# A change to a kernel

A Trainium2 kernel in raw Bass. Each change is traced through the code before it is run; then its result is given, and at the end why.

## The inputs

The reference program's inputs, by name, type and shape:

~~~text
L0_attn_hidden_states: float32 [8, 1024, 256]
L0_attn_norm_w: float32 [256]
L0_attn_norm_b: float32 [256]
L0_attn_in_proj_w: float32 [256, 1024]
L0_attn_conv_w: float32 [512, 4]
L0_attn_conv_b: float32 [512]
L0_attn_x_proj_w: float32 [512, 96]
L0_attn_dt_proj_w: float32 [64, 512]
L0_attn_dt_proj_b: float32 [512]
L0_attn_A_log: float32 [512, 16]
L0_attn_D_param: float32 [512]
L0_attn_out_proj_w: float32 [512, 256]
L0_ffn_w_gate: float32 [704, 256]
L0_ffn_w_up: float32 [704, 256]
L0_ffn_w_down: float32 [256, 704]
~~~

## The kernel

This version passes the check below. Parts that the changes do not touch are left out, as marked.

~~~python
from contextlib import ExitStack
import concourse.bass as bass
from concourse import mybir
ALU = mybir.AluOpType
ACT = mybir.ActivationFunctionType
AX_X = mybir.AxisListType.X
F32 = mybir.dt.float32
BF16 = mybir.dt.bfloat16
I32 = mybir.dt.int32
P = 128
EPS = 1e-5
QBLOCK = 16
MAGIC = 1.5 * 2.0**22
EXPONENT = 0x7F800000
BELOW_ONE = 1.0 - 2.0**-23
KNEE = 2.0**22 * 77.0 / 64.0
ROOT = (0.17 * 2.0**22) ** 0.5
def span(eng, step, first, last, body, base):
    lo = body
    rounds = (last - body - lo) // body
    for i in range(first, lo):
        step(i, base + i)
    with eng.Fori(0, rounds) as it:
        for j in range(body):
            step(lo + j, it * body + (base + lo + j))
    for i in range(lo + rounds * body, last):
        step(i, base + i)
def blocks(ap):
    return ap.rearrange("p (n b) -> p n b", b=QBLOCK)
def spread(ap):
    return ap.unsqueeze(2).to_broadcast([ap.shape[0], ap.shape[1], QBLOCK])
class Alloc:
    def __init__(self, nc, ctx, prefix):
        self.nc, self.ctx, self.prefix = nc, ctx, prefix
    def sb(self, name, shape, dt=F32):
        return self.ctx.enter_context(self.nc.sbuf_tensor(self.prefix + name, shape, dt))
    def ps(self, name, shape, dt=F32):
        return self.ctx.enter_context(self.nc.psum_tensor(self.prefix + "ps_" + name, shape, dt))
    def sem(self, name):
        return self.nc.alloc_semaphore(name=self.prefix + name)
CHUNKS = 4
SLOTS = 16
NCH = 8
NST = 16
TAPS = 4
RANK = 64
QT = 256
RING = 8
class MixerConstants:
    def __init__(self, a, D, DI, XP):
        KD = D // P
# ... lines 52 to 72 left out
def prepare(nc, ctx, block, pst, w_gate, w_up, w_down, ident, wgu, wd, wgu_out, wd_out, stored, const, norm_w,
            norm_b, in_proj_w, conv_w, conv_b, x_proj_w, dt_proj_w, dt_proj_b, A_log, D_param, out_proj_w):
    F, D = w_gate.shape
    RG = 88
    NG = F // RG
    ND = D // P
    KD = -(-F // P)
    LASTK = F - (KD - 1) * P
    DI = conv_w.shape[0]
    a = Alloc(nc, ctx, "prep_")
    raw = [a.sb("gate", [RG, NG * D]), a.sb("up", [RG, NG * D]), a.sb("down", [P, ND * F])]
    xn = [a.sb(f"scaled{w}", r.shape) for w, r in enumerate(raw)]
    e = [a.sb(f"binade{w}", r.shape) for w, r in enumerate(raw)]
# ... lines 86 to 112 left out
    for s in range(ND):
        for k in range(KD):
            c = min(P, F - k * P)
            turns.append((2, raw[2][:, s * F + k * P:s * F + k * P + c], P, c,
                          wd[0:c, k, s * P:(s + 1) * P]))
    @block.sync
    def _(sp):
# ... lines 120 to 140 left out
    def _(pool):
        nc.gpsimd.memset(ident[:, :], 0.0).then_inc(ident_zero, 1)
        pool.wait_ge(ident_zero, 1)
        nc.gpsimd.affine_select(out=ident[:, :], in_=ident[:, :], compare_op=ALU.not_equal, fill=1.0,
                                base=0, pattern=[[-1, P]], channel_multiplier=1).then_inc(ident_done, 1)
        G = nc.gpsimd
        def divide(w):
            pool.wait_ge(scales_done, w + 1)
            G.tensor_tensor(blocks(xn[w][:, :]), blocks(raw[w][:, :]), spread(recip[w][:, :]), ALU.mult)\
             .then_inc(divided, 1)
# ... lines 151 to 153 left out
        def then(ins):
            steps[0] += 1
            ins.then_inc(const_step, 1)
            pool.wait_ge(const_step, steps[0])
# ... lines 158 to 180 left out
    def _(dve):
        steps = [0]
        def then(ins):
            steps[0] += 1
            ins.then_inc(dve_step, 1)
            dve.wait_ge(dve_step, steps[0])
        def block_scales(w):
            m, s, r = amax[w], scale[w], recip[w]
            dve.wait_ge(loaded[w], 16)
            then(nc.vector.tensor_reduce(m[:, :], blocks(raw[w][:, :]), AX_X, ALU.max,
                                         apply_absolute_value=True))
            then(nc.vector.tensor_scalar(s[:, :], m[:, :], 1.0 / 6.0, 1e-12, ALU.mult, ALU.max))
            then(nc.vector.reciprocal(r[:, :], s[:, :]))
            nc.vector.tensor_scalar(r[:, :], r[:, :], BELOW_ONE, None, ALU.mult).then_inc(scales_done, 1)
        def to_grid(w):
            xs, es = xn[w][:, :], e[w][:, :]
            dve.wait_ge(divided, w + 1)
            then(nc.vector.tensor_scalar(es.bitcast(I32), xs.bitcast(I32), EXPONENT, None, ALU.bitwise_and))
            then(nc.vector.tensor_scalar(es, es, 1.0, None, ALU.max))
            then(nc.vector.scalar_tensor_tensor(xs, es, MAGIC, xs, ALU.mult, ALU.add))
            then(nc.vector.scalar_tensor_tensor(xs, es, MAGIC, xs, ALU.mult, ALU.subtract, reverse1=True))
            nc.vector.tensor_tensor(blocks(raw[w][:, :]), blocks(xs), spread(scale[w][:, :]), ALU.mult)\
              .then_inc(quantised, 1)
# ... lines 204 to 207 left out
        dve.wait_ge(ident_done, 1)
        nc.vector.tensor_reduce(red8[:, :], ident[:, :].rearrange("p (n d) -> p d n", d=NCH), AX_X, ALU.add)\
          .then_inc(red8_done, 1)
        to_grid(1)
        to_grid(2)
    @block.tensor
    def _(pe):
        pe.wait_ge(ident_done, 1)
        for n, (w, src, rows, cols, dst) in enumerate(turns):
            pe.wait_ge(quantised, w + 1)
            if n >= 2:
                pe.wait_ge(kept, n - 1)
            nc.tensor.transpose(pst[0:cols, n % 2, 0:rows], src, ident[0:rows, 0:rows]).then_inc(turned, 1)
        pe.wait_ge(alog_sorted, 1)
        pe.wait_ge(kept, len(turns) - 1)
        nc.tensor.transpose(pst[:, len(turns) % 2, 0:DI // NCH], alog_nd[:, :], ident[0:DI // NCH, 0:DI // NCH])\
          .then_inc(alog_turned, 1)
    @block.scalar
    def _(act):
        for n, (w, src, rows, cols, dst) in enumerate(turns):
            if w == 1 and turns[n - 1][0] == 0:
                act.wait_ge(ident_done, 1)
                act.wait_ge(mixer_loaded, mixer_loads)
                nc.scalar.activation(alog_nd[:, :].rearrange("g (n d) -> g n d", d=NCH),
                                     alog[:, :].rearrange("g (d n) -> g n d", d=NCH), ACT.Copy)\
                  .then_inc(alog_sorted, 1)
                for c in range(CHUNKS):
                    nc.scalar.activation(const.d_diag[:, c, :], ident[:, :], ACT.Copy, scale=const.dpar[:, c:c + 1])
                    for t in range(TAPS):
                        nc.scalar.activation(const.conv_diag[:, c, t, :], ident[:, :], ACT.Copy,
                                             scale=const.cw[:, c, t:t + 1])
            act.wait_ge(turned, n + 1)
            nc.scalar.activation(dst, pst[0:cols, n % 2, 0:rows], ACT.Copy).then_inc(kept, 1)
        act.wait_ge(alog_turned, 1)
        nc.scalar.activation(const.aneg[:, :], pst[:, len(turns) % 2, 0:DI // NCH], ACT.Exp).then_inc(alog_exp, 1)
        act.wait_ge(alog_exp, 1)
        nc.scalar.activation(const.aneg[:, :], const.aneg[:, :], ACT.Copy, scale=-1.0)
        act.wait_ge(kept, len(turns))
        act.dma_start(wgu_out, wgu[:, :, :]).then_inc(stored, 16)
        act.dma_start(wd_out[:, 0:KD - 1, :], wd[:, 0:KD - 1, :]).then_inc(stored, 16)
        act.dma_start(wd_out[0:LASTK, KD - 1, :], wd[0:LASTK, KD - 1, :]).then_inc(stored, 16)
    return alog_exp, 1
class FfnSignals:
    def __init__(self, a):
# ... lines 252 to 270 left out
        self.x_turned = a.sem("x_turned")
        self.xT_kept = a.sem("xT_kept")
        self.gate_up_done = a.sem("gate_up_done")
        self.silu_done = a.sem("silu_done")
        self.h_done = a.sem("h_done")
        self.hm_done = a.sem("hm_done")
        self.hs_done = a.sem("hs_done")
        self.hrc_done = a.sem("hrc_done")
        self.hr_done = a.sem("hr_done")
        self.hn_done = a.sem("hn_done")
        self.hk_done = a.sem("hk_done")
        self.hmagic_done = a.sem("hmagic_done")
        self.hround_done = a.sem("hround_done")
        self.hq_done = a.sem("hq_done")
        self.h_turned = a.sem("h_turned")
        self.hT_kept = a.sem("hT_kept")
        self.down_done = a.sem("down_done")
        self.y_done = a.sem("y_done")
        self.y_stored = [a.sem(f"y_stored{r}") for r in range(2)]
def ffn(nc, ctx, block, ps_turned, call, sig, src, dst, ident, wgu, wd,
        prepared=None, stored=None, wgu_in=None, wd_in=None):
    T, D = src.shape[0] // (2 * P), src.shape[1]
    F = wgu.shape[2] // 2
    NX, NH = D // QBLOCK, F // QBLOCK
    KX, KH = D // P, -(-F // P)
    LASTK = F - (KH - 1) * P
    base = call * T
    a = Alloc(nc, ctx, f"ffn{call + 1}_")
    x = a.sb("x", [P, 8, 2, D])
    stats = a.sb("stats", [P, 2, 6])
    mv = a.sb("mv", [P, 2, 2, 2])
    rstd = a.sb("rstd", [P, 2, 2])
    shift = a.sb("shift", [P, 2, 2])
    mhalf = a.sb("minus_half", [P, 2])
    minus = a.sb("minus_one", [P, 2])
    eps = a.sb("eps", [P, 2])
    xn = a.sb("xn", [P, 2, 2 * D])
    xt = a.sb("x_scaled", [P, 2 * D])
    xk = a.sb("x_square", [P, 2 * D], BF16)
    xm = a.sb("x_amax", [P, 2 * NX])
    xs = a.sb("x_scale", [P, 2, 2 * NX])
    xr = a.sb("x_recip", [P, 2 * NX])
    xq = a.sb("xq", [P, 2, 2 * D])
    xT = a.sb("xT", [P, 2, 2 * D])
    sg = a.sb("silu_gate", [P, 2, F])
    h = a.sb("h", [P, 2, 2 * F])
    hn = a.sb("h_scaled", [P, 2, 2 * F])
    hk = a.sb("h_square", [P, 2 * F], BF16)
    hm = a.sb("h_amax", [P, 2 * NH])
    hs = a.sb("h_scale", [P, 4, 2 * NH])
    hr = a.sb("h_recip", [P, 2 * NH])
    hq = a.sb("hq", [P, 2, 2 * F])
    hT = a.sb("hT", [P, 2, KH * P])
    y = a.sb("y", [P, 2, 2, D])
    psG = a.ps("gate_up", [P, 1536])
    psT = ps_turned[:, :, :].rearrange("p a b -> p (a b)")
    psH, psX = psT[:, 0:KH * P], psT[:, KH * P:KH * P + D]
    psD = a.ps("down", [P, 2, D])
    V = nc.vector
    def on(j, i, off):
        return j + off >= 0 and (not isinstance(i, int) or j + off < T)
    def load_count(t, tj):
        return 16 * (t // 8 + 1) if isinstance(t, int) else (t - tj % 8) * 2 + 16
    def store_count(t, tj):
        return 16 * (t // 2 + 1) if isinstance(t, int) else (t - tj % 2) * 8 + 16
    @block.sync
    def _(sp):
        def pair(dram, t):
            return dram[bass.ds(t * (2 * P), 2 * P), :].rearrange("(t p) d -> p t d", p=P)
        def step(j, i):
            if on(j, i, -2):
                sp.wait_ge(sig.y_done, i * 2 - 2)
            if on(j, i, 6):
                sp.dma_start(x[:, (j + 6) % 8, :, :], pair(src, i + (6 - base))).then_inc(sig.x_loaded[(j + 6) % 8], 16)
            if on(j, i, -2):
                sp.dma_start(pair(dst, i - (base + 2)), y[:, j % 2, :, :]).then_inc(sig.y_stored[j % 2], 16)
        step(-6, base - 6)
        step(-5, base - 5)
        if wgu_in is not None:
            sp.dma_start(wgu[:, :, :], wgu_in).then_inc(sig.w_loaded, 16)
            sp.dma_start(wd[:, 0:KH - 1, :], wd_in[:, 0:KH - 1, :]).then_inc(sig.w_loaded, 16)
            sp.dma_start(wd[0:LASTK, KH - 1, :], wd_in[0:LASTK, KH - 1, :]).then_inc(sig.w_loaded, 16)
        span(sp, step, -4, T + 2, 8, base)
        for r in range(2):
            sp.wait_ge(sig.y_stored[r], 16 * (T // 2) * (call + 1))
        if stored is not None:
            sp.wait_ge(stored, 48)
    @block.vector
    def _(dve):
        V.memset(eps[:, :], EPS)
        V.memset(minus[:, :], -1.0)
        V.memset(mhalf[:, :], -0.5).then_inc(sig.const_set, 1)
        def gated(t, j, i):
            dve.wait_ge(sig.silu_done, i * 2 + (t + 1))
            if t == 0 and on(j, i, -2):
                dve.wait_ge(sig.hn_done, i - 1)
            V.tensor_tensor(h[:, j % 2, t * F:(t + 1) * F], sg[:, t, :], psG[:, F:2 * F], ALU.mult)\
             .then_inc(sig.h_done, 1)
        def result(t, j, i):
            dve.wait_ge(sig.down_done, i * 2 + (t - 3))
            if t == 0 and on(j, i, -4):
                dve.wait_ge(sig.y_stored[j % 2], store_count(i - 4, j - 4))
            V.scalar_tensor_tensor(y[:, j % 2, t, :], psD[:, t, :], 0.5, x[:, (j - 2) % 8, t, :],
                                   ALU.mult, ALU.add).then_inc(sig.y_done, 1)
        def step(j, i):
            X1, X2, S, H, L, Y = (on(j, i, off) for off in (1, 2, 4, 0, -1, -2))
            s2, l2 = j % 2, (j - 1) % 2
            if H:
                gated(0, j, i)
            if S:
                dve.wait_ge(sig.x_loaded[(j + 4) % 8], load_count(i + 4, j + 4))
                if on(j, i, 3):
                    dve.wait_ge(sig.mv_done, i + 4)
                for t in range(2):
                    ins = V.bn_stats(stats[:, t, :], x[:, (j + 4) % 8, t, :])
                ins.then_inc(sig.stats_done, 1)
            if X1:
                dve.wait_ge(sig.xk_done, i + 2)
                if S:
                    dve.wait_ge(sig.stats_done, i + 5)
                    if on(j, i, 2):
                        dve.wait_ge(sig.shift_done, i + 3)
                V.scalar_tensor_tensor(xt[:, :], xk[:, :], KNEE, xt[:, :], ALU.add, ALU.add).then_inc(sig.xmagic_done, 1)
            if S:
                if not X1:
                    dve.wait_ge(sig.stats_done, i + 5)
                    if on(j, i, 2):
                        dve.wait_ge(sig.shift_done, i + 3)
                for t in range(2):
                    ins = V.bn_aggr(mv[:, j % 2, t, :], stats[:, t, :])
                ins.then_inc(sig.mv_done, 1)
            if X1:
                dve.wait_ge(sig.xmagic_done, i + 2)
                V.scalar_tensor_tensor(xt[:, :], xk[:, :], KNEE, xt[:, :], ALU.add, ALU.subtract, reverse1=True)\
                 .then_inc(sig.xround_done, 1)
                dve.wait_ge(sig.xround_done, i + 2)
                if on(j, i, -1):
                    dve.wait_ge(sig.x_turned, i * 2)
                V.tensor_tensor(blocks(xq[:, (j + 1) % 2, :]), blocks(xt[:, :]), spread(xs[:, (j + 1) % 2, :]),
                                ALU.mult).then_inc(sig.xq_done, 1)
            if Y:
                result(0, j, i)
            if L:
                dve.wait_ge(sig.hk_done, i)
                V.scalar_tensor_tensor(hn[:, l2, :], hk[:, :], KNEE, hn[:, l2, :], ALU.add, ALU.add)\
                 .then_inc(sig.hmagic_done, 1)
                dve.wait_ge(sig.hmagic_done, i)
                V.scalar_tensor_tensor(hn[:, l2, :], hk[:, :], KNEE, hn[:, l2, :], ALU.add, ALU.subtract, reverse1=True)\
                 .then_inc(sig.hround_done, 1)
            if H:
                gated(1, j, i)
            if X2:
                dve.wait_ge(sig.xn_done, i + 3)
                V.tensor_reduce(xm[:, :], blocks(xn[:, s2, :]), AX_X, ALU.max,
                                apply_absolute_value=True).then_inc(sig.xm_done, 1)
                dve.wait_ge(sig.xm_done, i + 3)
                V.tensor_scalar(xs[:, s2, :], xm[:, :], 1.0 / 6.0, 1e-12, ALU.mult, ALU.max)\
                 .then_inc(sig.xs_done, 1)
# ... lines 429 to 438 left out
                V.reciprocal(hr[:, :], hs[:, j % 4, :]).then_inc(sig.hrc_done, 1)
            if Y:
                result(1, j, i)
            if X2:
                dve.wait_ge(sig.xr_done, i + 3)
                if on(j, i, 1):
                    dve.wait_ge(sig.xq_done, i + 2)
                V.tensor_tensor(blocks(xt[:, :]), blocks(xn[:, s2, :]), spread(xr[:, :]), ALU.mult)\
                 .then_inc(sig.xt_done, 1)
        span(dve, step, -4, T + 2, 8, base)
    @block.gpsimd
    def _(pool):
        G = nc.gpsimd
        def step(j, i):
            if on(j, i, 4):
                m, r, f = mv[:, j % 2, :, :], rstd[:, j % 2, :], shift[:, j % 2, :]
                pool.wait_ge(sig.mv_done, i + 5)
                G.tensor_tensor(m[:, :, 1], m[:, :, 1], eps[:, :], ALU.add).then_inc(sig.var_eps, 1)
                pool.wait_ge(sig.var_eps, i + 5)
                if on(j, i, 2):
                    pool.wait_ge(sig.xn_done, i + 3)
                G.tensor_tensor(r, m[:, :, 1], mhalf[:, :], ALU.pow).then_inc(sig.rstd_done, 1)
                pool.wait_ge(sig.rstd_done, i + 5)
                G.tensor_tensor(f, m[:, :, 0], r, ALU.mult).then_inc(sig.mean_scaled, 1)
                pool.wait_ge(sig.mean_scaled, i + 5)
                G.tensor_tensor(f, f, minus[:, :], ALU.mult).then_inc(sig.shift_done, 1)
            if on(j, i, -1):
                l2 = (j - 1) % 2
                pool.wait_ge(sig.hround_done, i)
                if on(j, i, -3):
                    pool.wait_ge(sig.h_turned, i * 2 - 4)
                G.tensor_tensor(blocks(hq[:, l2, :]), blocks(hn[:, l2, :]), spread(hs[:, (j - 1) % 4, :]),
                                ALU.mult).then_inc(sig.hq_done, 1)
            if on(j, i, 0):
                pool.wait_ge(sig.hr_done, i + 1)
                if on(j, i, -2):
                    pool.wait_ge(sig.hq_done, i - 1)
                G.tensor_tensor(blocks(hn[:, j % 2, :]), blocks(h[:, j % 2, :]), spread(hr[:, :]),
                                ALU.mult).then_inc(sig.hn_done, 1)
        pool.wait_ge(sig.const_set, call + 1)
        span(pool, step, -4, T + 1, 8, base)
    @block.scalar
    def _(act):
        A = nc.scalar
        def keep_h(t, j, i):
            act.wait_ge(sig.h_turned, i * 2 + (t - 3))
            if on(j, i, -3):
                act.wait_ge(sig.down_done, i * 2 + (t - 5))
            A.activation(hT[:, t, 0:(KH - 1) * P], psH[:, 0:(KH - 1) * P], ACT.Copy)
            A.activation(hT[0:LASTK, t, (KH - 1) * P:KH * P],
                         psH[0:LASTK, (KH - 1) * P:KH * P], ACT.Copy).then_inc(sig.hT_kept, 1)
        def keep_x(t, j, i):
            act.wait_ge(sig.x_turned, i * 2 + (t + 3))
            if t == 0 and on(j, i, -1):
                act.wait_ge(sig.gate_up_done, i * 2)
            A.activation(xT[:, (j + 1) % 2, t * D:(t + 1) * D], psX, ACT.Copy).then_inc(sig.xT_kept, 1)
        def silu(t, j, i):
            act.wait_ge(sig.gate_up_done, i * 2 + (t + 1))
            A.activation(sg[:, t, :], psG[:, 0:F], ACT.Silu).then_inc(sig.silu_done, 1)
        def step(j, i):
            if on(j, i, 1):
                act.wait_ge(sig.xt_done, i + 2)
                if on(j, i, 0):
                    act.wait_ge(sig.xround_done, i + 1)
                A.activation(xk[:, :], xt[:, :], ACT.Square, scale=ROOT).then_inc(sig.xk_done, 1)
            if on(j, i, -2):
                keep_h(0, j, i)
            if on(j, i, 0):
                silu(0, j, i)
            if on(j, i, -1):
                act.wait_ge(sig.hn_done, i)
                if on(j, i, -2):
                    act.wait_ge(sig.hround_done, i - 1)
                A.activation(hk[:, :], hn[:, (j - 1) % 2, :], ACT.Square, scale=ROOT).then_inc(sig.hk_done, 1)
            if on(j, i, 3):
                s2 = (j + 3) % 2
                act.wait_ge(sig.shift_done, i + 4)
                if on(j, i, 1):
                    act.wait_ge(sig.xt_done, i + 2)
                for t in range(2):
                    ins = A.activation(xn[:, s2, t * D:(t + 1) * D], x[:, (j + 3) % 8, t, :], ACT.Identity,
                                       bias=shift[:, s2, t:t + 1], scale=rstd[:, s2, t:t + 1])
                ins.then_inc(sig.xn_done, 1)
            if on(j, i, 1):
                keep_x(0, j, i)
            if on(j, i, -2):
                keep_h(1, j, i)
            if on(j, i, 0):
                silu(1, j, i)
            if on(j, i, 1):
                keep_x(1, j, i)
            if on(j, i, 2):
                act.wait_ge(sig.xrc_done, i + 3)
                A.activation(xr[:, :], xr[:, :], ACT.Copy, scale=BELOW_ONE).then_inc(sig.xr_done, 1)
            if on(j, i, 0):
                act.wait_ge(sig.hrc_done, i + 1)
                A.activation(hr[:, :], hr[:, :], ACT.Copy, scale=BELOW_ONE).then_inc(sig.hr_done, 1)
        span(act, step, -3, T + 2, 8, base)
    @block.tensor
    def _(pe):
        M = nc.tensor.matmul
        def gate_up(t, j, i, part):
            if part == 0:
                if j == 0 and t == 0 and wgu_in is not None:
                    pe.wait_ge(sig.w_loaded, 48)
                if j == 0 and t == 0 and prepared is not None:
                    pe.wait_ge(*prepared)
                pe.wait_ge(sig.xT_kept, i * 2 + (t + 1))
                if t == 1 or on(j, i, -1):
                    pe.wait_ge(sig.h_done, i * 2 + t)
            for lo in ((0, 512), (1024,))[part]:
                hi = min(lo + 512, 2 * F)
                for k in range(KX):
                    ins = M(psG[:, lo:hi], xT[:, j % 2, (t * KX + k) * P:(t * KX + k + 1) * P],
                            wgu[:, k, lo:hi], start=(k == 0), stop=(k == KX - 1))
            if part == 1:
                ins.then_inc(sig.gate_up_done, 1)
        def turn_h(t, j, i):
            if t == 0:
                pe.wait_ge(sig.hq_done, i - 1)
            if t == 1 or on(j, i, -3):
                pe.wait_ge(sig.hT_kept, i * 2 + (t - 4))
            if t == 1 and on(j, i, 1):
                pe.wait_ge(sig.xT_kept, i * 2 + 3)
            if t == 0 and on(j, i, 0):
                pe.wait_ge(sig.xT_kept, i * 2 + 2)
            for k in range(KH):
                c = min(P, F - k * P)
                ins = nc.tensor.transpose(psH[0:c, k * P:(k + 1) * P],
                                          hq[:, j % 2, t * F + k * P:t * F + k * P + c], ident[:, :])
            ins.then_inc(sig.h_turned, 1)
        def turn_x(t, j, i):
            if t == 0:
                pe.wait_ge(sig.xq_done, i + 2)
            if t == 1 or on(j, i, 0):
                pe.wait_ge(sig.xT_kept, i * 2 + (t + 2))
            if on(j, i, -2):
                pe.wait_ge(sig.hT_kept, i * 2 + (t - 3))
            for k in range(KX):
                n = t * KX + k
                ins = nc.tensor.transpose(psX[:, k * P:(k + 1) * P], xq[:, (j + 1) % 2, n * P:(n + 1) * P], ident[:, :])
            ins.then_inc(sig.x_turned, 1)
        def down(t, j, i):
            pe.wait_ge(sig.hT_kept, i * 2 + (t - 3))
            if t == 1 or on(j, i, -3):
                pe.wait_ge(sig.y_done, i * 2 + (t - 4))
            for k in range(KH):
                c = min(P, F - k * P)
                ins = M(psD[:, t, 0:D], hT[0:c, t, k * P:(k + 1) * P], wd[0:c, k, :],
                        start=(k == 0), stop=(k == KH - 1))
            ins.then_inc(sig.down_done, 1)
        def step(j, i):
            for t in range(2):
                if on(j, i, 0):
                    gate_up(t, j, i, 0)
                if on(j, i, -2):
                    turn_h(t, j, i)
                if on(j, i, 0):
                    gate_up(t, j, i, 1)
                if on(j, i, -2):
                    down(t, j, i)
                if on(j, i, 1):
                    turn_x(t, j, i)
        span(pe, step, -1, T + 2, 8, base)
JOBS = [(0, "D", 2), (0, "D", 3), (1, "Z", 0), (2, "Z", 1), (7, "O", 0), (8, "T", 0), (9, "O", 1), (10, "P", 0),
        (10, "O", 2), (11, "P", 1), (12, "O", 3), (13, "C", 0), (14, "C", 1), (14, "D", 4), (15, "T", 1),
        (16, "C", 2), (17, "D", 5), (17, "C", 3), (18, "P", 2), (19, "P", 3), (20, "C", 4), (21, "X", 0),
        (21, "C", 5), (22, "C", 6), (24, "C", 7), (25, "T", 2), (25, "Z", 2), (26, "Z", 3), (27, "P", 4),
        (28, "X", 1), (29, "P", 5), (30, "C", 8), (32, "D", 6), (32, "C", 9), (33, "D", 7), (35, "C", 10),
        (35, "C", 11), (36, "T", 3), (36, "Z", 4), (37, "Z", 5), (39, "P", 6), (40, "X", 2), (40, "P", 7),
        (41, "C", 12), (42, "C", 13), (44, "C", 14), (45, "C", 15), (47, "X", 3), (48, "B", 0), (48, "B", 1),
        (49, "D", 0), (49, "D", 1), (50, "B", 2), (50, "B", 3), (55, "Z", 6), (56, "Z", 7)]
PER_BATCH = {"T": 4, "P": 8, "C": 16, "X": 4, "B": 4, "D": 8, "Z": 8, "O": 4}
SILU_SLOTS = {19: 0, 26: 1, 37: 2, 45: 3}
NORM_SLOTS = {3: 0, 8: 1, 16: 2, 26: 3}
LOAD_SLOTS = {0: (0, 1), 10: (2,), 18: (3,)}
LOG, ADD, SCALE = 2, 3, 4
CAST1, REST1, CAST2, CAST3 = 6, 7, 8, 9
SPREAD = 6
RES_SLOT = 40
SPREADS = 8
LATER = (0, 0, 0, 1)
STORE_SLOTS = {slot + 2: k for slot, kind, k in JOBS if kind == "O"}
GATE = 4
LEAD = 2
QUAD = 6
def round_jobs(r, n_batches, full):
    out = []
    for slot, kind, k in JOBS:
        rel = {"O": -1, "Z": 0}.get(kind, 1)
        if kind == "D" and k >= 2:
            rel = 0
        if not full:
            b = r + rel
            if b < 0 or b >= n_batches:
                continue
        out.append((slot, kind, rel, k))
    return out
def mixer(nc, src, dst, ident, B, const):
    N, D = src.shape
    L = N // B
    DI = CHUNKS * P
    XP = const.w_x.shape[2]
    KD = D // P
    SEL = 3 * 32
    with ExitStack() as ctx:
        a = Alloc(nc, ctx, "mix_")
        u = a.sb("u", [P, 2, CHUNKS, L])
        hnT = a.sb("hnT", [P, 2, KD, L])
        xp = a.sb("xp", [XP, 2, L])
        bc = a.sb("bc", [P, 2, 2, L])
        xin = a.sb("xin", [P, CHUNKS, TAPS - 1 + QT])
        xtok = a.sb("x_tokens", [P, 2, 2, D])
        stats = a.sb("stats", [P, 2, 6])
        mv = a.sb("mean_var", [P, 2, 2])
        vtwice = a.sb("var_twice", [P, 2])
        rstd = a.sb("rstd", [P, 2])
        shift = a.sb("shift", [P, 2])
# ... lines 657 to 663 left out
        xres = a.sb("x_residual", [P, 4, 2, D])
        ps_du = a.ps("du", [P, 2, 1024])
        ps_y = a.ps("y", [P, 1024])
        ps_job = a.ps("job", [P, 2, 512])
        delta_dram = nc.dram_tensor("delta_rows", [2, DI, L], F32, kind="Internal").ap()
        S = a.sem
# ... lines 670 to 690 left out
        def rounds(eng, program):
            pairs = (B - 2) // 2
            for r in range(-1, 1):
                program(r, r, False)
            if pairs > 0:
                with eng.Fori(0, pairs) as it:
                    for k in range(2):
                        program(1 + k, it * 2 + (1 + k), True)
            for r in range(1 + 2 * pairs, B + 1):
                program(r, r, False)
        def job_list(r, full):
            before = []
            if r > -1:
                before = [(s, k, rel - 1, n) for s, k, rel, n in round_jobs(r - 1, B, False)]
            mine = round_jobs(r, B, full)
            both = before + mine
            start = len(before)
            assert start % 2 == 0
            return [(s, k, rel, n, (m % 2), both[start + m - 2][1:] if start + m >= 2 else None)
                    for m, (s, k, rel, n) in enumerate(mine)]
        def nth(kind, b, n):
            return b * PER_BATCH[kind] + (n + 1)
        def core(r, full):
            return full or 0 <= r < B
        def ahead(r, R, slot, by):
            return (r, R, slot + by) if slot + by < 64 else (r + 1, R + 1, slot + by - 64)
        def chunk_turn(b, cc):
            return b * 2 + (cc // 2 if cc % 2 == 0 else (cc + 1) // 2)
        def chunk(b, c):
            return b * CHUNKS + (c + 1)
        @block.sync
        def _(sy):
            def load_tokens(b, q, first):
                if not first:
                    sy.wait_ge(made["T"], b * 4 + (q - 1))
                sy.dma_start(xtok[:, q % 2, :, :],
                             src[bass.ds(b * L + q * QT, QT), :].rearrange("(t p) d -> p t d", p=P))\
                  .then_inc(x_in[q % 2], 16)
            def restack(r, c, s):
                sy.wait_ge([cast1, cast2, cast3][s], chunk(r, c))
                for q in range(4):
                    sy.dma_start(stack[32 * s:32 * s + 32, c % 2, q, :], parts[32 * q:32 * q + 32, s, :])\
                      .then_inc(stacked[c % 2], 16)
            def keep_delta(b, par, c):
                sy.wait_ge(delta_done, chunk(b, c))
                sy.dma_start(delta_dram[par, c * P:(c + 1) * P, :], delta[:, :]).then_inc(delta_kept, 16)
            def spread_delta(r, R, slot):
                c, s = divmod(slot, SLOTS)
                n = R * 64 + (slot + 1)
                if s == 0:
                    sy.wait_ge(delta_kept, 16 * chunk(R, c))
                elif slot >= SPREADS or r > 0:
                    sy.wait_ge(scan_done, n - SPREADS + (1 if s == SLOTS - 1 else 0))
                row = c * P + 32 * (s % 4) + 8 * (s // 4)
                sy.dma_start(da[:, slot % SPREADS, :],
                             delta_dram[r % 2, row:row + NCH, :].unsqueeze(0).to_broadcast([NST, NCH, L]))\
                  .then_inc(spread_in[slot % SPREADS], 16)
            def program(r, R, full):
                for slot in range(64):
                    if full or r + 1 < B:
                        for q in LOAD_SLOTS.get(slot, ()):
                            load_tokens(R + 1, q, r == -1 and q < 2)
                    c, s = divmod(slot, SLOTS)
                    if (c < 3 and core(r, full)) or (c == 3 and (full or r + 1 < B)):
                        b, rb, cc = (R, r, c + 1) if c < 3 else (R + 1, r + 1, 0)
                        if s - LATER[c] == SCALE:
# ... lines 757 to 767 left out
        def _(pool):
            G = nc.gpsimd
# ... lines 770 to 783 left out
            def program(r, R, full):
                nxt = full or r + 1 < B
                for slot in range(64):
                    c, s = divmod(slot, SLOTS)
# ... lines 788 to 795 left out
                    par = (r if c < 3 else r + 1) % 2
                    if (c < 3 and core(r, full)) or (c == 3 and nxt):
                        n = chunk(b, cc)
                        if s - LATER[c] == ADD:
# ... lines 800 to 814 left out
        def _(act):
            A = nc.scalar
            def take(r, full, R, kind, rel, n, bank):
# ... lines 818 to 823 left out
                if kind == "T":
# ... lines 825 to 830 left out
                    ins.then_inc(taken[kind], 1)
                elif kind == "P":
                    q, h = divmod(n, 2)
                    if h == 0 and q > 0:
                        act.wait_ge(made["C"], b * 16 + 4 * q)
                        A.activation(xin[:, :, 0:TAPS - 1], xin[:, :, QT:QT + TAPS - 1], ACT.Copy).then_inc(hist, 1)
                        act.wait_ge(hist, b * 3 + q)
                    elif h == 0:
                        if not (isinstance(b, int) and b == 0):
                            act.wait_ge(made["C"], b * 16)
                        A.activation(xin[:, :, 0:TAPS - 1], const.zeros[:, :, :], ACT.Copy)
                    A.activation(xin[:, 2 * h:2 * h + 2, TAPS - 1:], job.rearrange("p (c t) -> p c t", c=2),
                                 ACT.Copy).then_inc(taken[kind], 1)
                elif kind == "C":
                    q, c = divmod(n, 4)
                    if n == 0 and not (isinstance(b, int) and b < 2):
                        act.wait_ge(made["O"], (b - 1) * 4)
                    A.activation(u[:, par, c, q * QT:(q + 1) * QT], job[:, 0:QT], ACT.Identity,
                                 bias=const.cb[:, c:c + 1]).then_inc(taken[kind], 1)
                elif kind == "X":
                    A.activation(xp[:, par, n * QT:(n + 1) * QT], job[0:XP, 0:QT], ACT.Copy).then_inc(taken[kind], 1)
                elif kind == "B":
                    which, h = divmod(n, 2)
                    A.activation(bc[:, par, which, h * 512:(h + 1) * 512], job, ACT.Copy).then_inc(taken[kind], 1)
                elif kind == "D":
                    c, h = divmod(n, 2)
                    if h == 0 and not (isinstance(b, int) and b * CHUNKS + c == 0):
# ... lines 858 to 860 left out
                    A.activation(du[:, h * 512:(h + 1) * 512], job, ACT.Abs, bias=const.dtb[:, c:c + 1])\
                     .then_inc(taken[kind], 1)
                elif kind == "Z":
                    c, h = divmod(n, 2)
                    act.wait_ge(made[kind], done)
# ... lines 866 to 868 left out
            def load_residual(r, R, k):
                if r > 0:
                    act.wait_ge(out_stored[k], 16 * R)
                act.dma_start(xres[:, k, :, :],
                             src[bass.ds(R * L + k * QT, QT), :].rearrange("(t p) d -> p t d", p=P))\
                  .then_inc(res_in[k], 16)
            def program(r, R, full):
                nxt = full or r + 1 < B
                jobs = job_list(r, full)
                for slot in range(64):
# ... lines 879 to 890 left out
                    if core(rr, full):
# ... lines 892 to 894 left out
                        A.activation(da[:, at % SPREADS, :], da[:, at % SPREADS, :], ACT.Exp,
                                     scale=const.aneg[:, qi:qi + 1]).then_inc(exp_done, 1)
                    if (full or r >= 1) and slot in STORE_SLOTS:
                        k = STORE_SLOTS[slot]
                        act.wait_ge(taken["O"], nth("O", R - 1, k))
# ... lines 900 to 904 left out
                    b, cc = (R, c + 1) if c < 3 else (R + 1, 0)
                    if (c < 3 and core(r, full)) or (c == 3 and nxt):
                        n = chunk(b, cc)
                        if s - LATER[c] == LOG:
# ... lines 909 to 912 left out
                        if s - LATER[c] == CAST1:
                            act.wait_ge(du_done, n)
                            if full or r > -1:
                                act.wait_ge(stacked[(cc + 1) % 2], 16 * 12 * chunk_turn(b, cc))
                            A.activation(parts[:, 0, :], du[:, :], ACT.Copy).then_inc(cast1, 1)
                        if s - LATER[c] == CAST2:
                            act.wait_ge(rest1, n)
                            A.activation(parts[:, 1, :], du[:, :], ACT.Copy).then_inc(cast2, 1)
                    if any(k == "Z" and sl == slot and n % 2 for sl, k, _, n, _, _ in jobs):
                        for sl, kind, rel, n, bank, _ in jobs:
# ... lines 923 to 931 left out
        def _(dve):
            V = nc.vector
            def scan(r, R, slot):
                n = R * 64 + (slot + 1)
                dve.wait_ge(exp_done, n)
                dve.wait_ge(dbu_done, n)
                if slot >= 8 or r > 0:
                    dve.wait_ge(y_made, R * 16 + (slot - 8) // 4 + 1)
                V.tensor_tensor_scan(w[:, slot % RING, :], da[:, slot % SPREADS, :], ps_du[:, slot % 2, :], 0.0,
                                     ALU.mult, ALU.add).then_inc(scan_done, 1)
            def program(r, R, full):
                nxt = full or r + 1 < B
                for slot in range(64):
                    c, s = divmod(slot, SLOTS)
                    if core(r, full):
# ... lines 947 to 954 left out
                        V.tensor_tensor(ps_du[:, slot % 2, :], ps_du[:, slot % 2, :], bc[:, r % 2, 0, :], ALU.mult)\
                         .then_inc(dbu_done, 1)
                    gated = core(r, full) if c > 0 else (full or r >= 1)
                    b, cc = (R, c - 1) if c > 0 else (R - 1, 3)
                    par = (r if c > 0 else r - 1) % 2
# ... lines 960 to 990 left out
            rounds(dve, program)
        @block.tensor
        def _(pe):
            M = nc.tensor.matmul
            def make(r, R, kind, rel, n, bank):
# ... lines 996 to 998 left out
                if kind == "T":
                    pe.wait_ge(normed, b * 4 + (n + 1))
                    for k in range(KD):
                        for t in range(2):
                            ins = nc.tensor.transpose(job[:, (2 * k + t) * P:(2 * k + t + 1) * P],
                                                      xtok[:, n % 2, t, k * P:(k + 1) * P], ident[:, :])
                elif kind == "P":
                    q, h = divmod(n, 2)
                    pe.wait_ge(taken["T"], b * 4 + (q + 1))
                    for c in range(2):
                        for k in range(KD):
                            ins = M(job[:, c * QT:(c + 1) * QT],
                                    const.w_in[:, k, (2 * h + c) * P:(2 * h + c + 1) * P],
                                    hnT[:, par, k, q * QT:(q + 1) * QT], start=(k == 0), stop=(k == KD - 1))
                elif kind == "C":
                    q, c = divmod(n, 4)
                    pe.wait_ge(taken["P"], b * 8 + (2 * q + 2))
                    for t in range(TAPS):
                        ins = M(job[:, 0:QT], const.conv_diag[:, c, t, :], xin[:, c, t:t + QT],
                                start=(t == 0), stop=(t == TAPS - 1))
                elif kind == "X":
                    pe.wait_ge(silu_u, b * 4 + (n + 1))
                    for c in range(CHUNKS):
                        ins = M(job[0:XP, 0:QT], const.w_x[:, c, :], u[:, par, c, n * QT:(n + 1) * QT],
                                start=(c == 0), stop=(c == CHUNKS - 1))
                elif kind == "B":
                    which, h = divmod(n, 2)
                    pe.wait_ge(taken["X"], b * 4 + 4)
                    ins = M(job, const.sel_bc[RANK:RANK + 2 * NST, which, :],
                            xp[RANK:RANK + 2 * NST, par, h * 512:(h + 1) * 512], start=True, stop=True)
                elif kind == "D":
                    c, h = divmod(n, 2)
                    pe.wait_ge(taken["X"], b * 4 + 4)
                    ins = M(job, const.w_dt[:, c * P:(c + 1) * P], xp[0:RANK, par, h * 512:(h + 1) * 512],
                            start=True, stop=True)
                elif kind == "Z":
                    c, h = divmod(n, 2)
                    pe.wait_ge(taken["T"], b * 4 + 4)
                    for k in range(KD):
                        ins = M(job, const.w_in[:, k, DI + c * P:DI + (c + 1) * P],
                                hnT[:, par, k, h * 512:(h + 1) * 512], start=(k == 0), stop=(k == KD - 1))
                elif kind == "O":
                    pe.wait_ge(yg_done, b * 4 + 4)
                    for t in range(2):
# ... lines 1043 to 1046 left out
            def sum_quad(r, R, m, h):
                c, i = divmod(m, 4)
                y = ps_y[:, h * 512:(h + 1) * 512]
                if i == 0 and h == 0 and (m > 0 or r > 0):
                    pe.wait_ge(yg_done, R * 4 + c)
                if h == 0:
# ... lines 1053 to 1062 left out
            def replicate(r, R, slot):
                c, s = divmod(slot, SLOTS)
                i, q = divmod(s, 4)
                if s == 0:
                    pe.wait_ge(stacked[c % 2], 16 * 12 * (R * 2 + (c // 2 + 1)))
                if slot > 1 or r > 0:
                    pe.wait_ge(scan_done, R * 64 + (slot - 1))
                for h in range(2):
                    ins = M(ps_du[:, slot % 2, h * 512:(h + 1) * 512], const.sel[0:SEL, i, :],
                            stack[:, c % 2, q, h * 512:(h + 1) * 512], start=True, stop=True)
                ins.then_inc(rep_du, 1)
            def program(r, R, full):
                jobs = job_list(r, full)
                for slot in range(64):
# ... lines 1077 to 1081 left out
                    for h in range(2):
                        m, late = divmod(slot - QUAD - h, 4)
                        if late == 0 and m >= 0 and core(r, full):
                            sum_quad(r, R, m, h)
                        if slot == QUAD + h - 4 and (full or r >= 1):
                            sum_quad(r - 1, R - 1, 15, h)
                    for sl, kind, rel, n, bank, prev in jobs:
# ... lines 1089 to 1094 left out
def macaron_kernel(nc, hidden, norm_w, norm_b, in_proj_w, conv_w, conv_b, x_proj_w, dt_proj_w, dt_proj_b,
                   A_log, D_param, out_proj_w, w_gate, w_up, w_down, out):
    B, L, D = hidden.shape
    F = w_gate.shape[0]
    tokens = hidden.rearrange("b l d -> (b l) d")
    result = out.rearrange("b l d -> (b l) d")
    after_ffn1 = nc.dram_tensor("after_ffn1", [B * L, D], F32, kind="Internal").ap()
    after_mixer = nc.dram_tensor("after_mixer", [B * L, D], F32, kind="Internal").ap()
    with ExitStack() as ctx:
        a = Alloc(nc, ctx, "")
        ident = a.sb("ident", [P, P])
        const = MixerConstants(Alloc(nc, ctx, "mix_"), D, conv_w.shape[0], x_proj_w.shape[1])
        sig = FfnSignals(Alloc(nc, ctx, "ffn_"))
        shapes = [P, D // P, 2 * F], [P, -(-F // P), D]
        wgu_fp4 = nc.dram_tensor("w_gate_up_fp4", shapes[0], F32, kind="Internal").ap()
        wd_fp4 = nc.dram_tensor("w_down_fp4", shapes[1], F32, kind="Internal").ap()
        with ExitStack() as of_ffn1:
            b = Alloc(nc, of_ffn1, "ffn1_")
            wgu, wd, stored = b.sb("w_gate_up", shapes[0]), b.sb("w_down", shapes[1]), b.sem("weights_stored")
            ps_turned = b.ps("turned", [P, 2, 512])
            block = of_ffn1.enter_context(nc.Block())
            prepared = prepare(nc, of_ffn1, block, ps_turned, w_gate, w_up, w_down, ident, wgu, wd, wgu_fp4,
                               wd_fp4, stored, const, norm_w, norm_b, in_proj_w, conv_w, conv_b, x_proj_w,
                               dt_proj_w, dt_proj_b, A_log, D_param, out_proj_w)
            ffn(nc, of_ffn1, block, ps_turned, 0, sig, tokens, after_ffn1, ident, wgu, wd, prepared, stored)
        mixer(nc, after_ffn1, after_mixer, ident, B, const)
        with ExitStack() as of_ffn2:
            b = Alloc(nc, of_ffn2, "ffn2_")
            wgu, wd = b.sb("w_gate_up", shapes[0]), b.sb("w_down", shapes[1])
            ps_turned = b.ps("turned", [P, 2, 512])
            block = of_ffn2.enter_context(nc.Block())
            ffn(nc, of_ffn2, block, ps_turned, 1, sig, after_mixer, result, ident, wgu, wd, None, None, wgu_fp4, wd_fp4)
_INS = ["L0_attn_hidden_states", "L0_attn_norm_w", "L0_attn_norm_b", "L0_attn_in_proj_w", "L0_attn_conv_w",
        "L0_attn_conv_b", "L0_attn_x_proj_w", "L0_attn_dt_proj_w", "L0_attn_dt_proj_b", "L0_attn_A_log",
        "L0_attn_D_param", "L0_attn_out_proj_w", "L0_ffn_w_gate", "L0_ffn_w_up", "L0_ffn_w_down"]
def kernel(**inputs):
# ... lines 1131 to 1137 left out
    for name in _INS:
        a = _np.ascontiguousarray(inputs[name])
        arrays[f"in_{name}_dram"] = a
        args.append(nc.dram_tensor(f"in_{name}_dram", a.shape, _mybir.dt.from_np(a.dtype), kind="ExternalInput").ap())
    shape = inputs["L0_attn_hidden_states"].shape
    args.append(nc.dram_tensor("out_0_dram", shape, _mybir.dt.float32, kind="ExternalOutput").ap())
# ... lines 1144 to 1147 left out
~~~

## The check

Each version is built for the chip and then run in the instruction-level simulator with its race detector on. The run must end, and the outputs must be finite and agree with the reference within bounds. A version can fail by a data race, a semaphore race, a deadlock, NaN or inf, wrong values, a read of memory that it has not written, or a refusal by the build. The simulator fills memory that was never written with NaN and refuses most reads of bytes that still belong to an earlier tile.

## Change 1, to the kernel above

~~~diff
--- before.py
+++ after.py
@@ -324,8 +324,9 @@
     y = a.sb("y", [P, 2, 2, D])
     psG = a.ps("gate_up", [P, 1536])
     psT = ps_turned[:, :, :].rearrange("p a b -> p (a b)")
-    psH, psX = psT[:, 0:KH * P], psT[:, KH * P:KH * P + D]
-    psD = a.ps("down", [P, 2, D])
+    psDX = a.ps("down", [P, 2, D])
+    psH, psD = psT[:, 0:KH * P], psDX[:, 0, :]
+    psX = [psDX[:, 1, :], psT[:, KH * P:KH * P + D]]
     V = nc.vector
     def on(j, i, off):
         return j + off >= 0 and (not isinstance(i, int) or j + off < T)
@@ -370,7 +371,7 @@
             dve.wait_ge(sig.down_done, i * 2 + (t - 3))
             if t == 0 and on(j, i, -4):
                 dve.wait_ge(sig.y_stored[j % 2], store_count(i - 4, j - 4))
-            V.scalar_tensor_tensor(y[:, j % 2, t, :], psD[:, t, :], 0.5, x[:, (j - 2) % 8, t, :],
+            V.scalar_tensor_tensor(y[:, j % 2, t, :], psD, 0.5, x[:, (j - 2) % 8, t, :],
                                    ALU.mult, ALU.add).then_inc(sig.y_done, 1)
         def step(j, i):
             X1, X2, S, H, L, Y = (on(j, i, off) for off in (1, 2, 4, 0, -1, -2))
@@ -491,7 +492,7 @@
             act.wait_ge(sig.x_turned, i * 2 + (t + 3))
             if t == 0 and on(j, i, -1):
                 act.wait_ge(sig.gate_up_done, i * 2)
-            A.activation(xT[:, (j + 1) % 2, t * D:(t + 1) * D], psX, ACT.Copy).then_inc(sig.xT_kept, 1)
+            A.activation(xT[:, (j + 1) % 2, t * D:(t + 1) * D], psX[t], ACT.Copy).then_inc(sig.xT_kept, 1)
         def silu(t, j, i):
             act.wait_ge(sig.gate_up_done, i * 2 + (t + 1))
             A.activation(sg[:, t, :], psG[:, 0:F], ACT.Silu).then_inc(sig.silu_done, 1)
@@ -558,10 +559,6 @@
                 pe.wait_ge(sig.hq_done, i - 1)
             if t == 1 or on(j, i, -3):
                 pe.wait_ge(sig.hT_kept, i * 2 + (t - 4))
-            if t == 1 and on(j, i, 1):
-                pe.wait_ge(sig.xT_kept, i * 2 + 3)
-            if t == 0 and on(j, i, 0):
-                pe.wait_ge(sig.xT_kept, i * 2 + 2)
             for k in range(KH):
                 c = min(P, F - k * P)
                 ins = nc.tensor.transpose(psH[0:c, k * P:(k + 1) * P],
@@ -570,35 +567,40 @@
         def turn_x(t, j, i):
             if t == 0:
                 pe.wait_ge(sig.xq_done, i + 2)
-            if t == 1 or on(j, i, 0):
-                pe.wait_ge(sig.xT_kept, i * 2 + (t + 2))
-            if on(j, i, -2):
-                pe.wait_ge(sig.hT_kept, i * 2 + (t - 3))
+                if on(j, i, -2):
+                    pe.wait_ge(sig.y_done, i * 2 - 3)
+            elif on(j, i, -2):
+                pe.wait_ge(sig.hT_kept, i * 2 - 2)
             for k in range(KX):
                 n = t * KX + k
-                ins = nc.tensor.transpose(psX[:, k * P:(k + 1) * P], xq[:, (j + 1) % 2, n * P:(n + 1) * P], ident[:, :])
+                ins = nc.tensor.transpose(psX[t][:, k * P:(k + 1) * P], xq[:, (j + 1) % 2, n * P:(n + 1) * P],
+                                          ident[:, :])
             ins.then_inc(sig.x_turned, 1)
         def down(t, j, i):
             pe.wait_ge(sig.hT_kept, i * 2 + (t - 3))
-            if t == 1 or on(j, i, -3):
+            if on(j, i, -3) or (t == 1 and on(j, i, -2)):
                 pe.wait_ge(sig.y_done, i * 2 + (t - 4))
+            if t == 1 and on(j, i, 1):
+                pe.wait_ge(sig.xT_kept, i * 2 + 3)
             for k in range(KH):
                 c = min(P, F - k * P)
-                ins = M(psD[:, t, 0:D], hT[0:c, t, k * P:(k + 1) * P], wd[0:c, k, :],
+                ins = M(psD, hT[0:c, t, k * P:(k + 1) * P], wd[0:c, k, :],
                         start=(k == 0), stop=(k == KH - 1))
             ins.then_inc(sig.down_done, 1)
         def step(j, i):
             for t in range(2):
                 if on(j, i, 0):
                     gate_up(t, j, i, 0)
+                if t == 1 and on(j, i, 1):
+                    turn_x(0, j, i)
                 if on(j, i, -2):
                     turn_h(t, j, i)
                 if on(j, i, 0):
                     gate_up(t, j, i, 1)
                 if on(j, i, -2):
                     down(t, j, i)
-                if on(j, i, 1):
-                    turn_x(t, j, i)
+                if t == 1 and on(j, i, 1):
+                    turn_x(1, j, i)
         span(pe, step, -1, T + 2, 8, base)
 JOBS = [(0, "D", 2), (0, "D", 3), (1, "Z", 0), (2, "Z", 1), (7, "O", 0), (8, "T", 0), (9, "O", 1), (10, "P", 0),
         (10, "O", 2), (11, "P", 1), (12, "O", 3), (13, "C", 0), (14, "C", 1), (14, "D", 4), (15, "T", 1),
~~~

### Trace

1. The hunks, in order.
   - Allocation: `psDX` takes the old `[P, 2, D]` down tensor. `psD` is its first half, `psX[0]` its second half, and `psX[1]` the old `psX` place in `psT`.
   - `result`: reads `psD` for both t.
   - `keep_x`: reads `psX[t]`.
   - `turn_h`: loses two `xT_kept` waits.
   - `turn_x`: loses the `xT_kept` wait; t=0 waits `y_done` at `i * 2 - 3`, t=1 waits `hT_kept` at `i * 2 - 2`.
   - `down`: both t write one `psD`; the `y_done` guard is restated and t=1 gains `xT_kept` at `i * 2 + 3`.
   - `step`: `turn_x(0)` moves behind `gate_up(1, part 0)`, before `turn_h(1)`.

2. Shapes and banks. F is a multiple of 88 and 2F fits in 1536. F=704 with D=256 fits the printed sizes: KH=6, LASTK=64, KX=2, and `KH * P + D` = 1024. `psH` is columns 0-767 of `psT`: all of its first bank and columns 512-767 of its second, call it T1. `psX[1]` is columns 768-1023, also in T1. `psDX` is 512 fp32, one bank, call it DX, shared by `psD` and `psX[0]`. Total PSUM is unchanged, and no matmul or transpose output crosses a bank.

3. Counts. In round i, `keep_x(t)` handles pair i+1 and brings `xT_kept` to 2i+3+t. `result(t)` and `keep_h(t)` handle pair i-2 and bring `y_done` and `hT_kept` to 2i-3+t. `turn_x(t)` brings `x_turned` to 2i+3+t. The second call has base = T with continuing semaphores, so the same numbers hold.

4. Is `psD` safe with one buffer for two t? `down(0)` of round i waits `y_done` 2i-4, which is `result(1)` of round i-1. `down(1)` waits 2i-3, `result(0)` of this round. At i=2 (call 0), `down(0)` skips the wait because nothing was read yet, and `down(1)` waits 1, as `t == 1 and on(j, i, -2)` requires. At T+1 the waits are 2T-2 and 2T-1. No unread result is overwritten.

5. Bank DX has PE writing, ScalarE reading `psX[0]` and VectorE reading `psD`. Each pair in turn:
   - `turn_x(0)` against `result(0)`: it waits `y_done` 2i-3, and `result(1)` of the previous round is below that.
   - `down(0)` against `keep_x(0)` of round i-1: `gate_up(0)` just waited `xT_kept` 2i+1, exactly that copy.
   - `down(1)` against `keep_x(0)` of round i: the added wait for 2i+3.
   - `keep_x(0)` against `result(0)`, both reads: `x_turned` 2i+3 comes from `turn_x(0)`, which waited for `result(0)`.
   - `result(1)` against `keep_x(0)`: `down_done` 2i-2 comes after `xT_kept` 2i+3.

   All five pairs are ordered. The transposes also fall outside each down accumulation group, so a cleared bit cannot break a sum.

6. Is `psX[0]` reused too soon? `turn_x(0)` in round i overwrites what `keep_x(0)` of round i-1 read; `gate_up(0)` waited 2i+1. For `psX[1]`, `gate_up(1)` waited 2i+2. In round -1 there is no earlier copy. At round T-1 no `turn_x` runs.

7. Could the new order deadlock? In round i, `turn_x(0)` needs `xq_done` i+2 and `y_done` 2i-3. VectorE issues `xq` and then `result(0)`; `result(0)` needs `down(0)`, already issued by PE. `down(0)` needs `keep_h(0)`, fed by `turn_h(0)`, also already issued. `down(1)` needs `keep_x(0)`, which ScalarE issues before `keep_h(1)`, and its `turn_x(0)` now precedes `turn_h(1)`. `keep_h(1)` follows `turn_h(1)`, and `turn_x(1)` waits for it last. `result(0)`'s `y_stored` wait concerns a store issued two steps earlier. At i=-1, 0 and 1 there are no H or Y waits in these calls. No cycle appears.

8. Bank T1: PE writes `psH` chunks 4 and 5 and `psX[1]`; ScalarE reads both. `turn_x(1)` waits `hT_kept` 2i-2, which is `keep_h(1)` of this round: ordered. `turn_h(1)` against `keep_x(1)` of round i-1: `gate_up(1, part 0)` waited `xT_kept` 2i+2: ordered. `keep_x(0)` no longer uses this bank, so the removed `if t == 1 and on(j, i, 1)` wait is not missed.

9. Is `turn_h(0)` of round i ordered after `keep_x(1)` of round i-1? The removed lines were `if t == 0 and on(j, i, 0):` with `pe.wait_ge(sig.xT_kept, i * 2 + 2)`, exactly that copy. What remains before it on PE:
   - `gate_up(0, part 0)`: `xT_kept` 2i+1, only `keep_x(0)`.
   - the same call's `h_done` 2i: `gated(1)` of round i-1, which follows `silu(1)`. ScalarE issues `silu(1)` and then `keep_x(1)`, so this stops one instruction short.
   - `turn_h(0)` itself: `hT_kept` 2i-4, `keep_h(1)` of round i-1, earlier still.
   - `hq_done` i-1: Pool's multiply in round i-1, behind `hround_done` i-1, which rests on `hk_done` from before `keep_x`. The later Pool multiply that waits `hr_done` is issued after this `hq` and does not count.

   Nothing reaches `keep_x(1)`.

10. Numbers for i=2 in call 0: `keep_x(1)` of round 1 brings `xT_kept` to 6. PE waits `xT_kept` 5, `h_done` 4 and `hq_done` 1, then transposes chunks 4 and 5 into T1 columns 512-767 while ScalarE may read columns 768-1023. The gap recurs for each round 2 to T-1. At round T the last `keep_x(1)` was in T-2, and `gate_up(1)` of T-1 waited for it.

11. Does it matter with disjoint bytes? The Trainium skill's PSUM page says a TensorE write and a ScalarE read in one bank and quadrant collide even at different addresses, and that guarding must be by bank. The transposes of chunk 4 write all 128 partitions and `keep_x` reads all 128, so quadrants coincide. In time the pair is likely apart: PE runs two gate-up slices between `turn_x(1)` and `turn_h(0)`, while ScalarE needs one short copy. A detector of actual overlap or only of bytes would be silent; one that asks for an ordering by bank reports it.

12. Does `prepare` conflict with the first `turn_x(1)`? Its ScalarE reads of `pst` precede the `xk` activation in ScalarE order, and `xq_done` depends on `xk_done`. Covered.

13. Weighing: values, counts, deadlock and bank DX all close. The one open place is T1, where `turn_h(0)` writes beside `keep_x(1)` of the previous round after its only ordering wait was removed. The forecast is a PSUM bank race there, first possible in round 2. The main uncertainty is whether the detector counts an unordered, byte-disjoint pair in one bank.

Verdict before the run: it fails with a data race (chance of passing: 35 in 100).

### Result

The version failed with a data race.

~~~text
PsumBankConflict: PSUM bank conflict (core 0): PE WRITE(ffn1_ps_turned) and the earlier Activation READ(ffn1_ps_turned) both use PSUM bank 1, partitions 0-31, and nothing orders them: the earlier instruction is Activation instruction #98 and engine PE is only synchronized with Activation instructions through #97.
Prior Instruction I-2399 : ACT Activation wait:S[ffn_x_turned]>=6 out=[dt.float32@ffn1_xT_set+256:[[1024, 128], [1, 256]]] in=[dt.float32@ffn1_ps_turned_set+768:[[1024, 128], [1, 256]], 0, 1, 0] func=ActivationFunctionType.Copy  update:S[ffn_xT_kept]++1
Current Instruction I-3318 :  PE Matmult out=[dt.float32@ffn1_ps_turned_set+512:[[1024, 128], [1, 128]]] in=[dt.float32@ident_set:[[128, 128], [1, 128]], dt.float32@ffn1_hq_set+512:[[2816, 128], [1, 128]]] start_tensor_calc=True stop_tensor_calc=True is_transpose=True tile_size=(128, 128) tile_position=(0, 0) 
~~~

## Trying a fix

Steps 9 and 10 found it. Activation #98, waiting `x_turned` 6, is `keep_x(1)` of round 1; the PE write at +512 from `hq`+512 is chunk 4 of `turn_h(0)` in round 2. A wait for `xT_kept` `i * 2 + 2` must precede it.

~~~diff
--- before.py
+++ after.py
@@ -560,4 +560,6 @@
             if t == 1 or on(j, i, -3):
                 pe.wait_ge(sig.hT_kept, i * 2 + (t - 4))
+            if t == 0 and on(j, i, 0):
+                pe.wait_ge(sig.xT_kept, i * 2 + 2)
             for k in range(KH):
                 c = min(P, F - k * P)
~~~

The wait reaches exactly the second copy of the previous round, in both calls. That copy depends on `turn_x(1)`, which PE issued a round earlier, so no cycle arises. At round T the guard is off, and `gate_up(1)` of T-1 already waited for 2T. The other pairs in both shared banks remain ordered as traced. The remaining risk is an ordering fault that the stop in round 2 hid, which looks small. Chance of passing: 91 in 100.

The patched version passed the check.

The run confirms that the restored wait closes the reported pair and that no further fault appears under the check; the patched version was not run on a chip. The patch cures the fault with a real ordering. It gives up overlap of `keep_x(1)` with the whole of `turn_h(0)`, although chunks 0 to 3 lie in the other bank. The rest of the change stays.

## Why change 1 failed

The rule is that a TensorE write and a ScalarE read of one PSUM bank and quadrant need an ordering even where their bytes differ; it comes from the message and from the Trainium skill's PSUM page. Before the change, the `t == 0` wait in `turn_h` supplied it. On a chip, that page gives a collision only if the accesses overlap in time, so harm is possible but not shown.

The trace in hindsight. The forecast was right. Step 9 decided it by following each remaining PE wait back and finding that `h_done` 2i "stops one instruction short"; step 10 named the very pair. The first result settles the doubt in steps 11 and 13: the checker does count an unordered pair in one bank with disjoint bytes. The patched version restores only the `t == 0` wait and passes, which agrees with step 8 that the `t == 1` wait is not missed, and with steps 5 and 7 on bank DX and deadlock. The operand row length 2816 in the message agrees with F=704 from step 2. Steps 9 and 10 hold, and neither rests on left-out lines.

To carry over. When a PSUM buffer is split so that one half moves to another bank and waits are deleted, check for each deleted wait which accesses of two engines still share a quadrant of the old bank, disjoint columns included, and follow the remaining waits to the exact last reader.
